# A change to a kernel

A Trainium2 kernel in raw Bass. Each change is traced through the code before it is run; then its result is given, and at the end why.

## The inputs

From the reference program:

~~~python
kernel_name = 'mk_cond_seq_d2_seqx_r4_13ce27'
~~~

The reference program's inputs, by name, type and shape:

~~~text
x: float32 [16, 256, 256]
cond_1024: float32 [16, 256]
mask_BxSxSx11_ik0: int32 [16, 256, 256, 11]
L0_cond_W_self: float32 [256, 512]
L0_cond_b_self: float32 [256]
L0_cond_w_bias: float32 [11]
L0_cond_b_bias: float32 []
L0_cond_Wq: float32 [2, 256, 256]
L0_cond_bq: float32 [2, 256]
L0_cond_Wk: float32 [2, 256, 256]
L0_cond_bk: float32 [2, 256]
L0_cond_Wout: float32 [2, 16, 16, 256]
L0_cond_bout: float32 [2, 256]
L1_cond_mat_qkv_w: float32 [768, 256]
L1_cond_q_bias: float32 [256]
L1_cond_v_bias: float32 [256]
L1_cond_scale_mul: float32 [1, 16, 1, 1]
L1_cond_proj_w: float32 [256, 256]
L1_cond_proj_b: float32 [256]
L1_cond_ada_w: float32 [1536, 256]
L1_cond_ada_b: float32 [1536]
L1_cond_fc1_w: float32 [1024, 256]
L1_cond_fc1_b: float32 [1024]
L1_cond_fc2_w: float32 [256, 1024]
L1_cond_fc2_b: float32 [256]
~~~

## The kernel

This version passes the check below. Parts that the changes do not touch are left out, as marked.

~~~python
from contextlib import ExitStack
import concourse.bass as bass
from concourse import mybir
from concourse.alu_op_type import AluOpType as ALU
F32 = mybir.dt.float32
BF16 = mybir.dt.bfloat16
F32R = mybir.dt.float32r
I32 = mybir.dt.int32
ACT = mybir.ActivationFunctionType
AX_X = mybir.AxisListType.X
P = 128
B, N, F = 16, 256, 256
T = N // P
C2 = F // P
H, HD = 16, 16
HT = P // HD
M, L = 20, 11
G4 = 4 * M
DFF = 1024
# ... lines 20 to 29 left out
def ge(eng, sem, value):
    if not isinstance(value, int) or value > 0:
# ... lines 32 to 44 left out
def following(f):
    return None if f is None or (isinstance(f, int) and f == B - 1) else f + 1
def build(nc, t):
    with ExitStack() as top:
        def alloc(scope, name, shape, dt=F32):
            return scope.enter_context(nc.sbuf_tensor(name, shape, dt))
        def sems(scope, *names):
            return [scope.enter_context(nc.semaphore(n)) for n in names]
        ps = top.enter_context(nc.psum_tensor("ps", [P, 8, 512], F32))
        x_res = alloc(top, "x_res", [P, B * T, F])
# ... lines 55 to 59 left out
        zero = alloc(top, "zero", [P, 1])
        head_of_row = alloc(top, "head_of_row", [P, HT])
        w_qkv = alloc(top, "w_qkv", [P, C2, 3 * F])
        w_proj = alloc(top, "w_proj", [P, C2, F])
        w_fc1 = alloc(top, "w_fc1", [P, C2, DFF])
        w_fc2 = alloc(top, "w_fc2", [P, DFF // P, F])
        ada = alloc(top, "ada", [P, 6 * C2, B])
        bias_qk = alloc(top, "bias_qk", [P, 2 * F])
        b_v = alloc(top, "b_v", [P, C2])
        b_proj = alloc(top, "b_proj", [P, C2])
        b_fc1 = alloc(top, "b_fc1", [P, DFF // P])
        b_fc2 = alloc(top, "b_fc2", [P, C2])
        head_scale = alloc(top, "head_scale", [P, H])
        late_weights, = sems(top, "late_weights")
        LATE = 9 * 16
        with ExitStack() as graph:
            w_x = alloc(graph, "w_x", [P, C2, F])
            w_q = alloc(graph, "w_q", [P, 2, C2, F])
            b_self = alloc(graph, "b_self", [P, C2])
            b_q = alloc(graph, "b_q", [P, 2, C2])
            b_out = alloc(graph, "b_out", [P, 2, C2])
            b_out_sum = alloc(graph, "b_out_sum", [P, C2])
            w_label = alloc(graph, "w_label", [P, L])
            b_label = alloc(graph, "b_label", [P, 1])
# ... lines 84 to 89 stand in the diff
            with ExitStack() as setup:
                w_c = alloc(setup, "w_c", [P, C2, F])
# ... lines 92 to 101 stand in the diff
                nz20 = alloc(setup, "nz20", [P, B * M])
# ... lines 103 to 114 stand in the diff
                    sp.dma_start(condT[:], t["condT"].rearrange("(k p) b -> p k b", p=P)).then_inc(first_in, 16)
                    sp.dma_start(w_c[:], t["w_selfT"][F:2 * F, :].rearrange("(k p) n -> p k n", p=P)).then_inc(first_in, 16)
                    sp.dma_start(w_x[:], t["w_selfT"][0:F, :].rearrange("(k p) n -> p k n", p=P)).then_inc(first_in, 16)
                    for k in range(C2):
                        sp.dma_start(x20[:, k, :].rearrange("p (b m) -> p b m", m=M),
                                     t["xT"][k * P:(k + 1) * P, :].rearrange("p (b n) -> p b n", b=B)[:, :, 0:M]
                                     ).then_inc(first_in, 16)
                    sp.dma_start(w_k[:], t["w_kT"].rearrange("d (k p) n -> p d k n", p=P)).then_inc(kv_in, 16)
                    sp.dma_start(w_o[:], t["w_oT"].rearrange("d (k p) n -> p d k n", p=P)).then_inc(kv_in, 16)
                    sp.dma_start(w_q[:], t["w_qT"].rearrange("d (k p) n -> p d k n", p=P)).then_inc(kv_in, 16)
                    sp.dma_start(w_ada[:], t["w_adaT"].rearrange("(k p) n -> p k n", p=P)).then_inc(ada_in, 16)
# ... lines 126 to 131 stand in the diff
                def _(pool):
                    nc.gpsimd.memset(ident[:], 0.0).then_inc(chain, 1)
                    nc.gpsimd.memset(head_of_row[:], 1.0).then_inc(chain, 1)
                    nc.gpsimd.memset(ones[:], 1.0).then_inc(consts_set, 1)
                    nc.gpsimd.memset(neg_half[:], -0.5).then_inc(consts_set, 1)
                    nc.gpsimd.memset(ln_eps[:], LN_EPS).then_inc(consts_set, 1)
                    nc.gpsimd.memset(zero[:], 0.0).then_inc(consts_set, 1)
                    pool.wait_ge(chain, 2)
                    nc.gpsimd.affine_select(out=ident[:], in_=ident[:], compare_op=ALU.not_equal, fill=1.0, base=0,
                                            pattern=[[-1, P]], channel_multiplier=1).then_inc(consts_set, 1)
                    nc.gpsimd.affine_select(out=head_of_row[:], in_=head_of_row[:], compare_op=ALU.is_ge, fill=0.0,
                                            base=0, pattern=[[-HD, HT]], channel_multiplier=1).then_inc(chain, 1)
                    pool.wait_ge(chain, 3)
                    nc.gpsimd.affine_select(out=head_of_row[:], in_=head_of_row[:], compare_op=ALU.is_ge, fill=0.0,
                                            base=HD - 1, pattern=[[HD, HT]], channel_multiplier=-1).then_inc(consts_set, 1)
                    pool.wait_ge(consts_set, 5)
                    nc.gpsimd.tensor_copy(ident_b[:], ident[:]).then_inc(consts_set, 1)
                @block.scalar
                def _(act):
                    for dst, src in ((b_self, t["b_self"]), (b_ada, t["b_ada"])):
                        act.dma_start(dst[:], src).then_inc(small_in, 16)
                    for dst, src in ((b_k, t["b_k"]), (b_q, t["b_q"]), (b_out, t["b_out"])):
                        act.dma_start(dst[:], src).then_inc(small_in, 16)
                    act.dma_start(w_label[:], t["w_label"].partition_broadcast(P)).then_inc(small_in, 16)
                    act.dma_start(b_label[:], t["b_label"].partition_broadcast(P)).then_inc(small_in, 16)
                    act.dma_start(scale_in[:], t["scale_mul"].partition_broadcast(P)).then_inc(small_in, 16)
# ... lines 158 to 168 stand in the diff
                    for c in range(2 * C2):
                        act.wait_ge(kv_mm, 2 * c + 1)
                        nc.scalar.activation(k_all[:, c, :], ps[:, 4, 0:B * M], ACT.Identity,
                                             bias=b_k[:, c // C2, c % C2:c % C2 + 1]).then_inc(kv_out, 1)
                        act.wait_ge(kv_mm, 2 * c + 2)
                        nc.scalar.activation(v_all[:, c, :], ps[:, 5, 0:B * M], ACT.Copy).then_inc(kv_out, 1)
                @block.vector
                def _(dve):
                    nc.vector.memset(bias_qk[:, F:2 * F], 0.0).then_inc(late_weights, 16)
                    dve.wait_ge(small_in, 9 * 16)
                    dve.wait_ge(chain, 3)
                    nc.vector.tensor_scalar(scale_in[:], scale_in[:], MAX_SCALE_MUL, None, ALU.min).then_inc(chain, 1)
                    nc.vector.tensor_scalar(b_q[:], b_q[:], float(HD) ** -0.5, None, ALU.mult).then_inc(chain, 1)
                    nc.vector.tensor_tensor(b_out_sum[:], b_out[:, 0, :], b_out[:, 1, :], ALU.add).then_inc(chain, 1)
                    dve.wait_ge(exp_made, 1)
                    nc.vector.tensor_scalar(sig[:], exp_neg[:], 1.0, None, ALU.add).then_inc(sig_made, 1)
                    dve.wait_ge(sig_made, 1)
                    nc.vector.reciprocal(sig[:], sig[:]).then_inc(sig_made, 1)
                    dve.wait_ge(sig_made, 2)
                    nc.vector.tensor_tensor(silu[:], condT[:], sig[:], ALU.mult).then_inc(silu_made, 1)
                    dve.wait_ge(cond_mm, 1)
                    nc.vector.tensor_copy(q_cond[:], ps[:, 0, 0:C2 * B].rearrange("p (k b) -> p k b", b=B)).then_inc(cond_out, 1)
                    dve.wait_ge(sum20_mm, 1)
                    nc.vector.tensor_scalar(nz20[:], ps[:, 1, 0:B * M], 0.0, None, ALU.not_equal).then_inc(nz_made, 1)
                    dve.wait_ge(nz_made, 1)
                    dve.wait_ge(cond_out, 1)
                    for k in range(C2):
                        nc.vector.tensor_tensor(cond20[:, k, :].rearrange("p (b m) -> p b m", m=M),
                                                nz20[:].rearrange("p (b m) -> p b m", m=M),
                                                q_cond[:, k, :].unsqueeze(2).broadcast_to([P, B, M]), ALU.mult).then_inc(cond20_made, 1)
                    dve.wait_ge(cond20_made, C2)
                    dve.wait_ge(feat20_mm, 1)
# ... lines 201 to 211 stand in the diff
                    for f in range(C2):
                        for k in range(C2):
                            mm = nc.tensor.matmul(ps[:, 0, f * B:(f + 1) * B], w_c[:, k, f * P:(f + 1) * P], condT[:, k, :],
                                                  start=(k == 0), stop=(k == C2 - 1))
                    mm.then_inc(cond_mm, 1)
                    pe.wait_ge(consts_set, 7)
                    for k in range(C2):
                        mm = nc.tensor.matmul(ps[:, 1, 0:B * M], ones[:], x20[:, k, :], start=(k == 0), stop=(k == C2 - 1))
                    mm.then_inc(sum20_mm, 1)
                    for f in range(C2):
                        for k in range(C2):
                            mm = nc.tensor.matmul(ps[:, 2 + f, 0:B * M], w_x[:, k, f * P:(f + 1) * P], x20[:, k, :],
                                                  start=(k == 0), stop=(k == C2 - 1))
                    mm.then_inc(feat20_mm, 1)
                    pe.wait_ge(kv_in, 48)
                    pe.wait_ge(feat20_made, C2)
                    for c in range(2 * C2):
                        d, f = c // C2, c % C2
                        for bank, w in ((4, w_k), (5, w_o)):
                            ge(pe, kv_out, 2 * c + bank - 5)
                            for k in range(C2):
# ... lines 233 to 248 stand in the diff
                x_res=x_res, ident=ident, ident_b=ident_b, neg_half=neg_half, ln_eps=ln_eps, zero=zero, w_qkv=w_qkv, w_proj=w_proj, ada=ada,
                bias_qk=bias_qk, b_v=b_v, b_proj=b_proj, head_scale=head_scale, late_weights=late_weights, LATE=LATE))
        with ExitStack() as ffn:
            ffn_block(nc, ffn, t, alloc, sems, ps, dict(
                x_res=x_res, ident=ident, neg_half=neg_half, ln_eps=ln_eps, zero=zero, w_fc1=w_fc1, w_fc2=w_fc2, ada=ada, b_fc1=b_fc1, b_fc2=b_fc2))
def halves(ps, bank):
    return ps[:, bank, :].rearrange("p (a n) -> p a n", a=2)
def graph_block(nc, scope, t, alloc, sems, ps, g):
    x_res, ident, ones, head_of_row = g["x_res"], g["ident"], g["ones"], g["head_of_row"]
    w_x, w_q, b_self, b_q, b_out_sum = g["w_x"], g["w_q"], g["b_self"], g["b_q"], g["b_out_sum"]
# ... lines 259 to 264 stand in the diff
    no_edge = alloc(scope, "no_edge", [P, E2])
    label_bias = alloc(scope, "label_bias", [P, E2])
    edge_bias = alloc(scope, "edge_bias", [P, 2, T, 2, M])
    nz = alloc(scope, "nz", [P, N])
    cond = alloc(scope, "cond", [P, C2, N])
    qT = alloc(scope, "qT", [P, 2, 2, C2, N])
    k_blocks = alloc(scope, "k_blocks", [P, 2, 2 * C2, HT, M])
    v_masked = alloc(scope, "v_masked", [P, 2 * C2, HT, M])
    v_blocks = alloc(scope, "v_blocks", [G4, 2, H // 2, 64])
    scores = alloc(scope, "scores", [P, 2, 2, T, H, M])
    row_max = alloc(scope, "row_max", [P, 2, T, H])
    total = alloc(scope, "row_sum", [P, 2, T, H])
    inverse = alloc(scope, "row_inverse", [P, 2, T, H])
    weightT = alloc(scope, "weightT", [G4, 2, T, 4, P])
    outT = alloc(scope, "outT", [P, C2, N])
# ... lines 280 to 291 stand in the diff
    def _(sp):
        def turn(f, b, c, par):
            if f is not None and not (isinstance(f, int) and f == 0):
                ge(sp, feat_mm, f - 1)
                sp.dma_start(xT[:, par], t["xT"][:, bass.ds(f * N, N)].rearrange("(k p) n -> p k n", p=P)).then_inc(xT_in[par], 16)
                ge(sp, lab_w, f - 1)
                ge(sp, cnt_made, f - 1)
                sp.dma_start(adj[:, par].rearrange("p (t e) -> p t e", t=T),
                             t["adj"][bass.ds(f * N, N), :].rearrange("(t p) e -> p t e", p=P)).then_inc(adj_in[par], 16)
            if b is not None:
                ge(sp, x_made, b - 1)
                sp.dma_start(x_in[:, 1 - par], t["x"][bass.ds(b * N, N), :].rearrange("(t p) f -> p t f", p=P)
                             ).then_inc(x_arrived[1 - par], 16)
        turns(turn, sp, 3)
    @block.gpsimd
    def _(pool):
        own = head_of_row[:].unsqueeze(2).broadcast_to([P, HT, M])
        def shift(b, par, d):
            pool.wait_ge(max_made, 2 * b + d + 1)
            nc.gpsimd.tensor_tensor(scores[:, par, d], scores[:, par, d], row_max[:, d].unsqueeze(3).broadcast_to([P, T, H, M]),
                                    ALU.subtract).then_inc(shifted, 1)
        def normalise(b, par, d):
            pool.wait_ge(rec_made, 2 * b + d + 1)
            nc.gpsimd.tensor_tensor(scores[:, par, d], scores[:, par, d], inverse[:, d].unsqueeze(3).broadcast_to([P, T, H, M]),
                                    ALU.mult).then_inc(norm_made, 1)
        def turn(f, b, c, par):
            if b is not None:
                shift(b, 1 - par, 0)
            if f is not None:
                ge(pool, aff_mm, 2 * (f - 1))
                for k in range(2 * C2):
                    nc.gpsimd.tensor_tensor(k_blocks[:, par, k], k_all[:, k, bass.ds(f * M, M)].unsqueeze(1).broadcast_to([P, HT, M]),
# ... lines 324 to 326 left out
            if f is not None:
                ge(pool, vt_mm, 2 * f)
                for k in range(2 * C2):
                    nc.gpsimd.tensor_tensor(v_masked[:, k], v_all[:, k, bass.ds(f * M, M)].unsqueeze(1).broadcast_to([P, HT, M]),
# ... lines 331 to 336 left out
    def _(act):
        def exponentials(b, par, d):
            act.wait_ge(shifted, 2 * b + d + 1)
            nc.scalar.activation(scores[:, par, d], scores[:, par, d], ACT.Exp).then_inc(exp_made, 1)
# ... lines 341 to 345 left out
        def take_weights(c, d):
            act.wait_ge(wT_mm, 2 * c + d + 1)
            ge(act, pv_mm, c)
            nc.scalar.activation(weightT[:, d], ps[0:G4, 6:8, :].rearrange("p t (c n) -> p t c n", c=4),
                                 ACT.Copy).then_inc(wT_out, 1)
        def turn(f, b, c, par):
            if f is not None:
                act.wait_ge(nz_made, f + 1)
                ge(act, feat_out, f)
                for k in range(C2):
                    nc.scalar.activation(cond[:, k, :], nz[:], ACT.Identity, bias=b_self[:, k:k + 1],
                                         scale=q_cond[:, k, bass.ds(f, 1)]).then_inc(cond_made, 1)
# ... lines 358 to 362 left out
            if b is not None:
                exponentials(b, 1 - par, 0)
                act.wait_ge(vt_mm, 2 * b + 2)
                ge(act, pv_mm, b - 1)
# ... lines 367 to 374 left out
    def _(dve):
        def raw_scores(b, par, d):
            dve.wait_ge(edge_made, b + 1)
            dve.wait_ge(aff_mm, 2 * b + d + 1)
            ge(dve, wT_mm, 2 * (b - 2) + d + 1)
            for tt in range(T):
                nc.vector.tensor_tensor(
                    scores[:, par, d, tt], ps[:, 4 + tt, 0:H * M].rearrange("p (h m) -> p h m", m=M),
                    edge_bias[:, par, tt, d, :].unsqueeze(1).broadcast_to([P, H, M]), ALU.add).then_inc(aff_out, 1)
# ... lines 384 to 389 left out
        def features(f):
            dve.wait_ge(feat_mm, f + 1)
            dve.wait_ge(cond_made, C2 * (f + 1))
            nc.vector.tensor_tensor(feat_at(f), halves(ps, 1), cond[:], ALU.add).then_inc(feat_out, 1)
        def label_products(f, par):
            dve.wait_ge(adj_in[par], loads(f, par))
            edges = adj[:, par].rearrange("p (e l) -> p e l", l=L)
            nc.vector.tensor_reduce(count[:], edges, AX_X, ALU.add).then_inc(cnt_made, 1)
            nc.vector.tensor_tensor(weighted[:].rearrange("p (e l) -> p e l", l=L), edges,
                                    w_label[:].unsqueeze(1).broadcast_to([P, E2, L]), ALU.mult).then_inc(lab_w, 1)
        def label_sums(f, par):
            dve.wait_ge(cnt_made, f + 1)
            nc.vector.tensor_scalar(no_edge[:], count[:], 0.0, NEG, ALU.is_le, ALU.mult).then_inc(neg_made, 1)
            dve.wait_ge(lab_w, f + 1)
            nc.vector.tensor_reduce(label_bias[:], weighted[:].rearrange("p (e l) -> p e l", l=L), AX_X,
                                    ALU.add).then_inc(lab_made, 1)
        def edge_biases(f, par):
            dve.wait_ge(neg_made, f + 1)
            dve.wait_ge(lab_made, f + 1)
            nc.vector.scalar_tensor_tensor(out=edge_bias[:, par].rearrange("p t d m -> p (t d m)"), in0=label_bias[:],
                                           scalar=b_label[:, 0:1], in1=no_edge[:], op0=ALU.add, op1=ALU.add).then_inc(edge_made, 1)
        def sums(b, par, d):
            dve.wait_ge(exp_made, 2 * b + d + 1)
            nc.vector.tensor_reduce(total[:, d], scores[:, par, d], AX_X, ALU.add).then_inc(sum_made, 1)
            dve.wait_ge(sum_made, 2 * b + d + 1)
            nc.vector.reciprocal(inverse[:, d], total[:, d]).then_inc(rec_made, 1)
        def take_output(c):
            dve.wait_ge(pv_mm, c + 1)
            ge(dve, out_mm, c)
            for k in range(C2):
                nc.vector.scalar_tensor_tensor(out=outT[:, k, :], in0=halves(ps, 1)[:, k, :], scalar=b_out_sum[:, k:k + 1],
                                               in1=feat_at(c)[:, k, :], op0=ALU.add, op1=ALU.add).then_inc(outT_made, 1)
        def residual(c, par):
            dve.wait_ge(out_mm, c + 1)
            dve.wait_ge(x_arrived[par], loads(c, par))
            dve.wait_ge(outT_made, C2 * (c + 1))
# ... lines 426 to 431 stand in the diff
                features(f)
            if b is not None:
                raw_scores(b, 1 - par, 0)
            if f is not None:
                label_products(f, par)
            if b is not None:
                raw_scores(b, 1 - par, 1)
            if c is not None:
                take_output(c)
            if b is not None:
                sums(b, 1 - par, 0)
            if f is not None:
                label_sums(f, par)
            if b is not None:
                sums(b, 1 - par, 1)
            if f is not None:
# ... lines 448 to 453 stand in the diff
        def raw_scores(b, par, d):
            pe.wait_ge(q_out, 4 * b + 2 * d + 2)
            pe.wait_ge(kb_made, 2 * C2 * (b + 1))
            ge(pe, aff_out, T * (2 * b + d))
            if d == 0:
                pe.wait_ge(nz_made, B if following(b) is None else b + 2)
                pe.wait_ge(vm_made, 2 * C2 * (b + 1))
                ge(pe, x_made, b - 1)
            else:
                pe.wait_ge(vt_mm, 2 * b + 1)
            for tt in range(T):
                for k in range(C2):
                    mm = nc.tensor.matmul(ps[:, 4 + tt, k * HT * M:(k + 1) * HT * M], qT[:, par, d, k, tt * P:(tt + 1) * P],
                                          k_blocks[:, par, C2 * d + k].rearrange("p h m -> p (h m)"), start=True, stop=True)
            mm.then_inc(aff_mm, 1)
        def row_sums(f, par):
            pe.wait_ge(xT_in[par], loads(f, par))
            ge(pe, aff_out, 2 * T * (f - 1))
            for k in range(C2):
                mm = nc.tensor.matmul(halves(ps, 4)[:, 0, :], ones[:], xT[:, par, k, :], start=(k == 0), stop=(k == C2 - 1))
            mm.then_inc(sums_mm, 1)
        def features(f, par):
            ge(pe, outT_made, C2 * (f - 2))
            for m in range(C2):
                for k in range(C2):
                    mm = nc.tensor.matmul(halves(ps, 1)[:, m, :], w_x[:, k, m * P:(m + 1) * P], xT[:, par, k, :],
                                          start=(k == 0), stop=(k == C2 - 1))
            mm.then_inc(feat_mm, 1)
        def queries(f, d):
            pe.wait_ge(feat_out, f + 1)
            ge(pe, q_out, 2 * C2 * f)
            for m in range(C2):
                for k in range(C2):
                    mm = nc.tensor.matmul(halves(ps, 2 + d)[:, m, :], w_q[:, d, k, m * P:(m + 1) * P], feat_at(f)[:, k, :],
                                          start=(k == 0), stop=(k == C2 - 1))
            mm.then_inc(q_mm, 1)
        def values_transposed(b, j):
            for k in range(2 * C2):
                o = (2 * k + j) * 64
                mm = nc.tensor.transpose(ps[0:G4, 0, o:o + 64],
# ... lines 494 to 500 stand in the diff
                for k in range(4):
                    mm = nc.tensor.transpose(ps[0:G4, 6 + tt, k * P:(k + 1) * P],
                                             scores[:, par, d, tt, 4 * k:4 * k + 4].rearrange("p h m -> p (h m)"), ident[:])
            mm.then_inc(wT_mm, 1)
        def output_channels(c, par, fronts):
            pe.wait_ge(wT_out, 2 * c + 2)
            pe.wait_ge(feat_out, fronts)
            pe.wait_ge(vb_made, c + 1)
            for m in range(C2):
                for d in range(2):
                    for j in range(2):
                        mm = nc.tensor.matmul(halves(ps, 1)[64 * j:64 * j + 64, m, :], v_blocks[:, par, 2 * (C2 * d + m) + j, :],
                                              weightT[:, d, :, 2 * m + j, :], start=(d == 0), stop=(d == 1))
            mm.then_inc(pv_mm, 1)
        def output_tokens(c, backs):
            pe.wait_ge(outT_made, C2 * (c + 1))
            pe.wait_ge(vb_made, backs)
            for tt in range(T):
                for k in range(C2):
                    mm = nc.tensor.transpose(ps[:, 0, (C2 * tt + k) * P:(C2 * tt + k + 1) * P], outT[:, k, tt * P:(tt + 1) * P],
                                             ident[:])
            mm.then_inc(out_mm, 1)
        def turn(f, b, c, par):
# ... lines 524 to 529 stand in the diff
                raw_scores(b, 1 - par, 0)
                values_transposed(b, 0)
            if c is not None:
                weights_of(c, par, 1)
            if f is not None:
                queries(f, 0)
            if b is not None:
                raw_scores(b, 1 - par, 1)
                values_transposed(b, 1)
            if c is not None:
                output_channels(c, par, B if f is None else f + 1)
            if f is not None:
                queries(f, 1)
            if c is not None:
                output_tokens(c, B if b is None else b + 1)
        turns(turn, pe, 3)
def norm_stats(nc, x_res, b, stats, stats_made):
    for tt in range(T):
        nc.vector.bn_stats(stats[:, tt, :], x_res[:, bass.ds(b * T + tt, 1), :].rearrange("p a f -> p (a f)")).then_inc(stats_made, 1)
def norm_moments(nc, stats, mean_var, mv_made):
    for tt in range(T):
        nc.vector.bn_aggr(mean_var[:, tt, :], stats[:, tt, :]).then_inc(mv_made, 1)
def norm_root(pool, nc, b, mean_var, g, var_eps, rstd, mv_made, eps_made, rstd_made):
    pool.wait_ge(mv_made, T * (b + 1))
    nc.gpsimd.tensor_tensor(var_eps[:], mean_var[:, :, 1], g["ln_eps"][:, 0:T], ALU.add).then_inc(eps_made, 1)
    pool.wait_ge(eps_made, b + 1)
    nc.gpsimd.tensor_tensor(rstd[:], var_eps[:], g["neg_half"][:, 0:T], ALU.pow).then_inc(rstd_made, 1)
def attention_block(nc, scope, t, alloc, sems, ps, g):
    x_res, ident, ident_b = g["x_res"], g["ident"], g["ident_b"]
    w_qkv, w_proj, ada, bias_qk = g["w_qkv"], g["w_proj"], g["ada"], g["bias_qk"]
    b_v, b_proj, head_scale = g["b_v"], g["b_proj"], g["head_scale"]
# ... lines 561 to 566 left out
    x_hat = alloc(scope, "x_hat", [P, T, F])
    x1T = alloc(scope, "x1T", [P, 2, C2, N])
    qk = alloc(scope, "qk", [P, T, 2 * F])
    squares = alloc(scope, "squares", [P, T, 2 * F])
# ... lines 571 to 575 left out
    qkn = alloc(scope, "qkn", [P, T, 2 * F])
# ... lines 577 to 586 left out
    o_tok = alloc(scope, "o_tok", [P, T, F])
# ... lines 588 to 590 left out
    (stats_made, mv_made, eps_made, rstd_made, xhat_made, xt_mm, x1_out, qk_mm, qk_out, v_mm, v_out, sq_made, ss_made,
     root_step, qkn_made, qkt_mm, high_made, rest_made, mid_made, low_made, parts_out, stack_in, s_mm, max_made, m_mm, m_out,
     m_low_in, m_high_in, st_mm, exp_made, pv_mm, os_out, otok_mm, den_made, otok_made, ot_mm, ot_out, proj_mm, proj_out,
     res_mm, res_made, ones_set, gated_bias) = sems(
# ... lines 595 to 615 left out
    def _(sp):
        def max_row(b, par, i):
            sp.wait_ge(m_out, 2 * b + i + 1)
            sp.dma_start(q_stack[KROWS:KROWS + 1, par, HT * i:HT * (i + 1)], neg_maxT[:, i, :]).then_inc(m_row_in[i], 16)
        def turn(f, b, c, d, par):
            if c is not None:
                max_row(c, par, 1)
            if f is not None:
                ge(sp, stack_in, f * (9 * 16))
                for part, made in enumerate((high_made, mid_made, low_made)):
                    for w in range(2):
                        sp.wait_ge(made, 2 * f + w + 1)
                        sp.dma_start(parts_dram[w, :, part], parts[:, w, part]).then_inc(parts_out, 16)
            if b is not None:
                max_row(b, 1 - par, 0)
            if f is not None:
                sp.wait_ge(parts_out, 6 * 16 * (f + 1))
                ge(sp, st_mm, f * 8 - 8)
# ... lines 634 to 637 left out
                for slot, part in enumerate(Q_PARTS):
                    sp.dma_start(rows(q_stack, slot, 1), whole(0, part, 1)).then_inc(stack_in, 16)
                for slot, n in ((0, 3), (3, 2), (5, 1)):
                    sp.dma_start(rows(k_stack, slot, n), whole(1, 0, n)).then_inc(stack_in, 16)
        turns(turn, sp, 4)
# ... lines 643 to 655 left out
    def _(act):
        def shift_scale(n, par):
            act.wait_ge(xt_mm, n + 1)
            ge(act, v_mm, n - 1)
            for k in range(C2):
                nc.scalar.activation(x1T[:, par, k, :], halves(ps, 1)[:, k, :], ACT.Identity,
                                     bias=ada[:, 4 * C2 + k, bass.ds(n, 1)],
                                     scale=ada[:, 2 * C2 + k, bass.ds(n, 1)]).then_inc(x1_out, 1)
# ... lines 664 to 667 left out
        def take_v(b, par):
            act.wait_ge(v_mm, b + 1)
            ge(act, pv_mm, 4 * (b - 1))
            if isinstance(b, int):
# ... lines 672 to 678 left out
        def probabilities(c, s):
            act.wait_ge(st_mm, 8 * c + s + 1)
            ge(act, pv_mm, 4 * c + s // 2 - 1)
            nc.scalar.activation(probsT[:, s % 4, :], ps[:, 6:8, :].rearrange("p a n -> p (a n)"),
                                 ACT.Exp).then_inc(exp_made, 1)
        def take_sums(c, i):
            act.wait_ge(pv_mm, 4 * c + 2 * i + 2)
            ge(act, otok_mm, c)
            nc.scalar.activation(o_sumsT[:, i, :], ps[:, 2, :], ACT.Copy).then_inc(os_out, 1)
        def add_bias_v(d):
            act.wait_ge(ot_mm, d + 1)
            ge(act, proj_mm, d)
            for k in range(C2):
                nc.scalar.activation(oT[:, k, :], halves(ps, 0)[:, k, :], ACT.Identity, bias=b_v[:, k:k + 1]).then_inc(ot_out, 1)
        def gate(d):
            act.wait_ge(proj_mm, d + 1)
            ge(act, res_mm, d)
            if isinstance(d, int):
                ge(act, gated_bias, C2)
            for k in range(C2):
                nc.scalar.activation(projT[:, k, :], halves(ps, 1)[:, k, :], ACT.Identity, bias=b_gated[:, k, bass.ds(d, 1)],
                                     scale=ada[:, k, bass.ds(d, 1)]).then_inc(proj_out, 1)
# ... lines 701 to 734 left out
    def _(dve):
# ... lines 736 to 741 left out
        def take_qk(f, tt):
            dve.wait_ge(qk_mm, T * f + tt + 1)
            ge(dve, sq_made, T * f)
            nc.vector.tensor_tensor(qk[:, tt, :], ps[:, tt, :], bias_qk[:], ALU.add).then_inc(qk_out, 1)
# ... lines 746 to 749 left out
        def sum_squares(f, tt):
            dve.wait_ge(sq_made, T * f + tt + 1)
            nc.vector.tensor_reduce(sum_sq[:, tt * 2 * H:(tt + 1) * 2 * H], squares[:, tt].rearrange("p (h d) -> p h d", d=HD), AX_X,
                                    ALU.add).then_inc(ss_made, 1)
        def first_guess(f):
# ... lines 755 to 758 left out
            link(f, 4, nc.vector.tensor_scalar(root[1][:].bitcast(I32), root[0][:].bitcast(I32), -1.0, SEED, ALU.mult, ALU.add))
        def newton(f, n):
# ... lines 761 to 763 left out
            link(f, 3 * n + 7, nc.vector.scalar_tensor_tensor(out=new[:], in0=root_err[:], scalar=1.5, in1=old[:],
                                                              op0=ALU.add, op1=ALU.mult))
# ... lines 766 to 796 left out
        def residual(d):
            dve.wait_ge(res_mm, d + 1)
            x = x_res[:, bass.ds(d * T, T), :].rearrange("p t f -> p (t f)")
            nc.vector.tensor_tensor(x, ps[:, 0, :], x, ALU.add).then_inc(res_made, 1)
# ... lines 801 to 806 left out
        dve.wait_ge(g["late_weights"], g["LATE"])
        for k in range(C2):
            nc.vector.tensor_scalar(b_gated[:, k, :], ada[:, k, :], b_proj[:, k:k + 1], None, ALU.mult).then_inc(gated_bias, 1)
# ... lines 810 to 844 left out
    def _(pe):
        pe.wait_ge(g["late_weights"], g["LATE"])
# ... lines 847 to 856 left out
        def make_qk(f, par, tt):
            pe.wait_ge(x1_out, C2 * (f + 1))
            if tt == 0:
                ge(pe, res_made, f - 3)
                if isinstance(f, int):
                    ge(pe, rest_made, 2 * f)
            for k in range(C2):
                mm = nc.tensor.matmul(ps[:, tt, :], x1T[:, par, k, tt * P:(tt + 1) * P], w_qkv[:, k, 0:2 * F],
                                      start=(k == 0), stop=(k == C2 - 1))
            mm.then_inc(qk_mm, 1)
        def make_v(b, par, f):
# ... lines 868 to 871 left out
            for tt in range(T):
                for k in range(C2):
                    mm = nc.tensor.matmul(halves(ps, 0)[:, tt, :], x1T[:, par, k, tt * P:(tt + 1) * P], w_qkv[:, k, 2 * F:3 * F],
# ... lines 875 to 897 left out
        def split_qk(f, d):
            pe.wait_ge(qkn_made, f + 1)
            for w in range(2):
# ... lines 901 to 904 left out
                for tt in range(T):
                    for k in range(C2):
                        mm = nc.tensor.transpose(halves(ps, 1 - w)[:, k, tt * P:(tt + 1) * P],
                                                 qkn[:, tt, w * F + k * P:w * F + (k + 1) * P], ident[:])
                mm.then_inc(qkt_mm, 1)
        def col_scores(c, par, s):
            if isinstance(c, int) and c == 0 and s == 0:
# ... lines 912 to 914 left out
            ge(pe, exp_made, 8 * c + s)
# ... lines 916 to 921 left out
        def values(c, par, hg):
            if hg % 2 == 0:
                ge(pe, os_out, 2 * c + hg // 2)
            pe.wait_ge(exp_made, 8 * c + 2 * hg + 2)
# ... lines 926 to 932 left out
            mm.then_inc(pv_mm, 1)
        def output_tokens(d, f):
            pe.wait_ge(os_out, 2 * (d + 1))
            pe.wait_ge(v_out, min(d + 3, B) if isinstance(d, int) else d + 3)
# ... lines 937 to 953 left out
        def project(d, f):
# ... lines 955 to 957 left out
            for m in range(C2):
                for k in range(C2):
                    mm = nc.tensor.matmul(halves(ps, 1)[:, m, :], w_proj[:, k, m * P:(m + 1) * P], oT[:, k, :],
# ... lines 961 to 971 left out
        def turn(f, b, c, d, par):
            for s in range(SLOTS):
# ... lines 974 to 995 left out
                if c is not None and s in VALUES:
                    values(c, par, VALUES.index(s))
# ... lines 998 to 1003 left out
def ffn_block(nc, scope, t, alloc, sems, ps, g):
    x_res, ident, ada = g["x_res"], g["ident"], g["ada"]
    w_fc1, w_fc2, b_fc1, b_fc2 = g["w_fc1"], g["w_fc2"], g["b_fc1"], g["b_fc2"]
# ... lines 1007 to 1020 left out
    x_hat = alloc(scope, "x_hat_f", [P, TT, F])
    w1_parts = [alloc(scope, f"w1_{n}", [P, C2, DFF], F32R) for n in ("high", "low")]
    w2_parts = [alloc(scope, f"w2_{n}", [P, DT, F], F32R) for n in ("high", "low")]
# ... lines 1024 to 1029 left out
    result = alloc(scope, "result", [P, 2, T * F])
    (stats_made, mv_made, eps_made, rstd_made, xhat_made, xt_mm, x2_out, x2_high, x2_low, fc1_mm, gelu_made, h_high, h_low,
     fc2_first, fc2_mm, gated_dve, gated_act, out_mm, result_made, w1_high, w1_low, w2_high, w2_low, b2_made) = sems(
# ... lines 1033 to 1035 left out
    stored = sems(scope, "stored_even", "stored_odd")
# ... lines 1037 to 1044 left out
    def _(sp):
        for b in range(B):
            sp.wait_ge(result_made, b + 1)
            sp.dma_start(t["out"][b * N:(b + 1) * N, :].rearrange("(t p) f -> p t f", p=P),
                         result[:, b % 2, :].rearrange("p (t f) -> p t f", t=T)).then_inc(stored[b % 2], 16)
        for par in range(2):
            sp.wait_ge(stored[par], 16 * (B // 2))
    @block.gpsimd
    def _(pool):
        def root(n):
            pool.wait_ge(mv_made, TT * (n + 1))
            nc.gpsimd.tensor_tensor(var_eps[:], mean_var[:, :, 1], g["ln_eps"][:], ALU.add).then_inc(eps_made, 1)
# ... lines 1057 to 1069 left out
    def _(act):
        def shift_scale(n):
            act.wait_ge(xt_mm, n + 1)
            ge(act, x2_low, C2 * n)
            for k in range(C2):
                for h in range(2):
                    b = 2 * n + h
                    nc.scalar.activation(half(x2T[:, k, :], h), half(ps[:, XT_BANK + k, :], h), ACT.Identity,
                                         bias=ada[:, 5 * C2 + k, b:b + 1], scale=ada[:, 3 * C2 + k, b:b + 1]).then_inc(x2_out, 1)
        def gate(n):
            act.wait_ge(fc2_mm, DT * (n + 1))
            ge(act, out_mm, 2 * n)
            if n == 0:
                act.wait_ge(b2_made, 1)
            for h in range(2):
                b = 2 * n + h
                nc.scalar.activation(half(outT[:, 1, :], h), half(ps[:, FC2_BANK + 1, :], h), ACT.Identity,
                                     bias=b2_gated[:, b:b + 1], scale=ada[:, C2 + 1, b:b + 1]).then_inc(gated_act, 1)
        def w1_up(c):
            nc.scalar.activation(w1_chunk(w1_parts[0], c), w1_chunk(w_fc1, c), ACT.Copy).then_inc(w1_high, 1)
        def w2_up(c):
            nc.scalar.activation(w2_chunk(w2_parts[0], c), w2_chunk(w_fc2, c), ACT.Copy).then_inc(w2_high, 1)
# ... lines 1092 to 1094 left out
        for s in range(STEPS):
# ... lines 1096 to 1098 left out
            nc.scalar.activation(hidden[:, s % RAW, :], ps[:, s % FC1_BANKS, :], ACT.Gelu, bias=b_fc1[:, m:m + 1]).then_inc(gelu_made, 1)
# ... lines 1100 to 1118 left out
    def _(dve):
# ... lines 1120 to 1132 left out
        def w1_down(c):
            dve.wait_ge(w1_high, c + 1)
            nc.vector.tensor_tensor(w1_chunk(w1_parts[1], c), w1_chunk(w_fc1, c), w1_chunk(w1_parts[0], c),
                                    ALU.subtract).then_inc(w1_low, 1)
        def w2_down(c):
            dve.wait_ge(w2_high, c + 1)
            nc.vector.tensor_tensor(w2_chunk(w2_parts[1], c), w2_chunk(w_fc2, c), w2_chunk(w2_parts[0], c),
# ... lines 1140 to 1150 left out
        def gate(n):
            dve.wait_ge(fc2_first, n + 1)
            ge(dve, out_mm, 2 * n)
            for h in range(2):
                b = 2 * n + h
                nc.vector.tensor_scalar(half(outT[:, 0, :], h), half(ps[:, FC2_BANK, :], h), b_fc2[:, 0:1], ada[:, C2, b:b + 1],
                                        ALU.add, ALU.mult).then_inc(gated_dve, 1)
        def add_residual(b):
            dve.wait_ge(out_mm, b + 1)
            ge(dve, stored[b % 2], 16 * (b // 2))
            nc.vector.tensor_tensor(result[:, b % 2, :], ps[:, OUT_BANK, :], x_res[:, b * T:(b + 1) * T, :].rearrange("p t f -> p (t f)"),
                                    ALU.add).then_inc(result_made, 1)
        statistics(0)
        moments(0)
        nc.vector.tensor_scalar(b2_gated[:], ada[:, C2 + 1, :], b_fc2[:, 1:2], None, ALU.mult).then_inc(b2_made, 1)
# ... lines 1166 to 1198 left out
    def _(pe):
# ... lines 1200 to 1237 left out
        def back_to_tokens(b):
# ... lines 1239 to 1245 left out
            mm.then_inc(out_mm, 1)
        norm_transposed(0)
        for s in range(STEPS + LAG):
# ... lines 1249 to 1253 left out
            if m in OUT_AT and 0 < n < PAIRS:
                back_to_tokens(2 * (n - 1) + OUT_AT.index(m))
# ... lines 1256 to 1259 left out
def kernel(x, cond_1024, mask_BxSxSx11_ik0, L0_cond_W_self, L0_cond_b_self, L0_cond_w_bias, L0_cond_b_bias, L0_cond_Wq,
# ... lines 1261 to 1269 left out
    flat = np.asarray(x).reshape(B * N, F)
    mask = np.asarray(mask_BxSxSx11_ik0)
    adj = np.stack([mask[:, :, :M, :], np.swapaxes(mask[:, :M, :, :], 1, 2)], axis=2)
    arrays = {
        "x": flat, "xT": flat.T, "adj": adj.reshape(B * N, 2 * M * L), "condT": np.asarray(cond_1024).T,
        "w_selfT": np.asarray(L0_cond_W_self).T, "b_self": columns(L0_cond_b_self),
        "w_label": L0_cond_w_bias, "b_label": np.asarray(L0_cond_b_bias).reshape(1),
        "w_qT": np.swapaxes(L0_cond_Wq, 1, 2), "b_q": columns(L0_cond_bq), "w_kT": np.swapaxes(L0_cond_Wk, 1, 2), "b_k": columns(L0_cond_bk),
        "w_oT": np.swapaxes(np.asarray(L0_cond_Wout).reshape(2, F, F), 1, 2), "b_out": columns(L0_cond_bout),
        "w_qkvT": np.asarray(L1_cond_mat_qkv_w).T, "b_qkv_q": L1_cond_q_bias, "b_v": columns(L1_cond_v_bias),
        "scale_mul": np.asarray(L1_cond_scale_mul).reshape(H), "w_projT": np.asarray(L1_cond_proj_w).T,
        "b_proj": columns(L1_cond_proj_b), "w_adaT": np.asarray(L1_cond_ada_w).T, "b_ada": columns(L1_cond_ada_b),
        "w_fc1T": np.asarray(L1_cond_fc1_w).T, "b_fc1": columns(L1_cond_fc1_b), "w_fc2T": np.asarray(L1_cond_fc2_w).T,
        "b_fc2": columns(L1_cond_fc2_b),
# ... lines 1284 to 1290 left out
    tensors["out"] = nc.dram_tensor("out_x", (B * N, F), F32, kind="ExternalOutput").ap()
    build(nc, tensors)
    ran = run_bass_kernel_spmd(nc, [sent], core_ids=[0])
    return ran.results[0]["out_x"].reshape(B, N, F)
~~~

## The check

Each version is built for the chip and then run in the instruction-level simulator with its race detector on. The run must end, and the outputs must be finite and agree with the reference within bounds. A version can fail by a data race, a semaphore race, a deadlock, NaN or inf, wrong values, a read of memory that it has not written, or a refusal by the build. The simulator fills memory that was never written with NaN and refuses most reads of bytes that still belong to an earlier tile.

## Change 1, to the kernel above

~~~diff
--- before.py
+++ after.py
@@ -84,6 +84,10 @@
             q_cond = alloc(graph, "q_cond", [P, C2, B])
             k_all = alloc(graph, "k_all", [P, 2 * C2, B * M])
             v_all = alloc(graph, "v_all", [P, 2 * C2, B * M])
+            w_ada = alloc(graph, "w_ada", [P, C2, 6 * F])
+            b_ada = alloc(graph, "b_ada", [P, 6 * C2])
+            silu = alloc(graph, "silu", [P, C2, B])
+            ada_in, = sems(graph, "ada_in")
             xT = alloc(graph, "xT", [P, 2, C2, N])
             adj = alloc(graph, "adj", [P, 2, T * 2 * M * L], I32)
             xT_in, adj_in = (sems(graph, f"{n}_even", f"{n}_odd") for n in ("xT_in", "adj_in"))
@@ -92,10 +96,7 @@
                 w_k = alloc(setup, "w_k", [P, 2, C2, F])
                 w_o = alloc(setup, "w_o", [P, 2, C2, F])
                 b_k = alloc(setup, "b_k", [P, 2, C2])
-                w_ada = alloc(setup, "w_ada", [P, C2, 6 * F])
-                b_ada = alloc(setup, "b_ada", [P, 6 * C2])
                 condT = alloc(setup, "condT", [P, C2, B])
-                silu = alloc(setup, "silu", [P, C2, B])
                 exp_neg = alloc(setup, "exp_neg", [P, C2, B])
                 sig = alloc(setup, "sig", [P, C2, B])
                 x20 = alloc(setup, "x20", [P, C2, B * M])
@@ -103,12 +104,12 @@
                 cond20 = alloc(setup, "cond20", [P, C2, B * M])
                 feat20 = alloc(setup, "feat20", [P, C2, B * M])
                 scale_in = alloc(setup, "scale_in", [P, H])
-                (consts_set, first_in, ada_in, kv_in, small_in, exp_made, sig_made, silu_made, cond_mm,
+                (consts_set, first_in, kv_in, small_in, exp_made, sig_made, silu_made, cond_mm,
                  cond_out, sum20_mm, nz_made, cond20_made, feat20_mm, feat20_made, kv_mm, kv_out,
-                 ada_mm, ada_out, chain) = sems(
-                    setup, "consts_set", "first_in", "ada_in", "kv_in", "small_in", "exp_made", "sig_made",
+                 chain) = sems(
+                    setup, "consts_set", "first_in", "kv_in", "small_in", "exp_made", "sig_made",
                     "silu_made", "cond_mm", "cond_out", "sum20_mm", "nz_made", "cond20_made",
-                    "feat20_mm", "feat20_made", "kv_mm", "kv_out", "ada_mm", "ada_out", "setup_chain")
+                    "feat20_mm", "feat20_made", "kv_mm", "kv_out", "setup_chain")
                 block = setup.enter_context(nc.Block())
                 @block.sync
                 def _(sp):
@@ -126,6 +127,11 @@
                     sp.dma_start(xT[:, 0], t["xT"][:, 0:N].rearrange("(k p) n -> p k n", p=P)).then_inc(xT_in[0], 16)
                     sp.dma_start(adj[:, 0].rearrange("p (t e) -> p t e", t=T),
                                  t["adj"][0:N, :].rearrange("(t p) e -> p t e", p=P)).then_inc(adj_in[0], 16)
+                    for dst, src in ((w_qkv, t["w_qkvT"]), (w_proj, t["w_projT"]), (w_fc1, t["w_fc1T"]),
+                                     (w_fc2, t["w_fc2T"])):
+                        sp.dma_start(dst[:], src.rearrange("(k p) n -> p k n", p=P)).then_inc(late_weights, 16)
+                    for dst, src in ((b_v, t["b_v"]), (b_proj, t["b_proj"]), (b_fc1, t["b_fc1"]), (b_fc2, t["b_fc2"])):
+                        sp.dma_start(dst[:], src).then_inc(late_weights, 16)
                     sp.wait_ge(kv_in, 48)
                     sp.wait_ge(small_in, 9 * 16)
                 @block.gpsimd
@@ -158,11 +164,6 @@
                     act.dma_start(bias_qk[:, 0:F], t["b_qkv_q"].partition_broadcast(P)).then_inc(small_in, 16)
                     act.wait_ge(first_in, 80)
                     nc.scalar.activation(exp_neg[:], condT[:], ACT.Exp, scale=-1.0).then_inc(exp_made, 1)
-                    for dst, src in ((w_qkv, t["w_qkvT"]), (w_proj, t["w_projT"]), (w_fc1, t["w_fc1T"]),
-                                     (w_fc2, t["w_fc2T"])):
-                        act.dma_start(dst[:], src.rearrange("(k p) n -> p k n", p=P)).then_inc(late_weights, 16)
-                    for dst, src in ((b_v, t["b_v"]), (b_proj, t["b_proj"]), (b_fc1, t["b_fc1"]), (b_fc2, t["b_fc2"])):
-                        act.dma_start(dst[:], src).then_inc(late_weights, 16)
                     act.wait_ge(small_in, 9 * 16)
                     act.wait_ge(chain, 4)
                     nc.scalar.activation(head_scale[:], scale_in[:], ACT.Exp).then_inc(exp_made, 1)
@@ -201,11 +202,6 @@
                     for k in range(C2):
                         nc.vector.scalar_tensor_tensor(out=feat20[:, k, :], in0=ps[:, 2 + k, 0:B * M], scalar=b_self[:, k:k + 1],
                                                        in1=cond20[:, k, :], op0=ALU.add, op1=ALU.add).then_inc(feat20_made, 1)
-                    dve.wait_ge(ada_mm, 1)
-                    for j in range(6 * C2):
-                        scaled = 2 * C2 <= j < 4 * C2
-                        nc.vector.tensor_scalar(ada[:, j, :], ps[:, 6, j * B:(j + 1) * B], b_ada[:, j:j + 1],
-                                                1.0 if scaled else 0.0, ALU.add, ALU.add).then_inc(ada_out, 1)
                 @block.tensor
                 def _(pe):
                     pe.wait_ge(first_in, 80)
@@ -233,16 +229,9 @@
                                 mm = nc.tensor.matmul(ps[:, bank, 0:B * M], w[:, d, k, f * P:(f + 1) * P], feat20[:, k, :],
                                                       start=(k == 0), stop=(k == C2 - 1))
                             mm.then_inc(kv_mm, 1)
-                    pe.wait_ge(ada_in, 16)
-                    pe.wait_ge(silu_made, 1)
-                    for j in range(6 * C2):
-                        for k in range(C2):
-                            mm = nc.tensor.matmul(ps[:, 6, j * B:(j + 1) * B], w_ada[:, k, j * P:(j + 1) * P], silu[:, k, :],
-                                                  start=(k == 0), stop=(k == C2 - 1))
-                    mm.then_inc(ada_mm, 1)
             graph_block(nc, graph, t, alloc, sems, ps, dict(
                 x_res=x_res, ident=ident, ones=ones, head_of_row=head_of_row, w_x=w_x, w_q=w_q, b_self=b_self, b_q=b_q,
-                b_out_sum=b_out_sum, w_label=w_label, b_label=b_label, q_cond=q_cond, k_all=k_all, v_all=v_all, xT=xT, adj=adj,
+                b_out_sum=b_out_sum, w_label=w_label, b_label=b_label, q_cond=q_cond, k_all=k_all, v_all=v_all, xT=xT, adj=adj, ada=ada, w_ada=w_ada, b_ada=b_ada, silu=silu, ada_in=ada_in,
                 xT_in=xT_in, adj_in=adj_in))
         with ExitStack() as attention:
             attention_block(nc, attention, t, alloc, sems, ps, dict(
@@ -259,6 +248,7 @@
     w_label, b_label, q_cond, k_all, v_all = g["w_label"], g["b_label"], g["q_cond"], g["k_all"], g["v_all"]
     E2 = T * 2 * M
     xT, adj, xT_in, adj_in = g["xT"], g["adj"], g["xT_in"], g["adj_in"]
+    ada, w_ada, b_ada, silu, ada_in = g["ada"], g["w_ada"], g["b_ada"], g["silu"], g["ada_in"]
     x_in = alloc(scope, "x_in", [P, 2, T, F])
     weighted = alloc(scope, "weighted", [P, E2 * L])
     count = alloc(scope, "count", [P, E2])
@@ -280,12 +270,13 @@
     x_arrived = sems(scope, "x_in_arrived_even", "x_in_arrived_odd")
     (sums_mm, nz_made, cond_made, feat_mm, feat_out, q_mm, q_out, kb_made, vm_made, vt_mm,
      vb_made, cnt_made, lab_w, lab_made, neg_made, edge_made, aff_mm, aff_out, max_made, shifted, exp_made,
-     sum_made, rec_made, norm_made, wT_mm, wT_out, pv_mm, outT_made, out_mm, x_made) = sems(
+     sum_made, rec_made, norm_made, wT_mm, wT_out, pv_mm, outT_made, out_mm, x_made, ada_mm, ada_out) = sems(
         scope, "sums_mm", "nz_made_g", "cond_made", "feat_mm", "feat_out", "q_mm", "q_out",
         "kb_made", "vm_made", "vt_mm", "vb_made", "cnt_made", "lab_w", "lab_made", "neg_made", "edge_made",
         "aff_mm", "aff_out", "max_made", "shifted", "exp_made_g", "sum_made", "rec_made", "norm_made", "wT_mm", "wT_out",
-        "pv_mm", "outT_made", "out_mm", "x_made")
+        "pv_mm", "outT_made", "out_mm", "x_made", "ada_mm", "ada_out")
     block = scope.enter_context(nc.Block())
+    ADA_AT = (0, 1)
     def feat_at(b):
         return x_res[:, bass.ds(b * T, T), :]
     @block.sync
@@ -426,6 +417,12 @@
             nc.vector.scalar_tensor_tensor(
                 out=x_res[:, bass.ds(c * T, T), :].rearrange("p t f -> p (t f)"), in0=ps[:, 0, :], scalar=0.0,
                 in1=x_in[:, par].rearrange("p t f -> p (t f)"), op0=ALU.max, op1=ALU.add).then_inc(x_made, 1)
+        def take_ada(i):
+            dve.wait_ge(ada_mm, i + 1)
+            for j in range(3 * C2 * i, 3 * C2 * (i + 1)):
+                scaled = 2 * C2 <= j < 4 * C2
+                nc.vector.tensor_scalar(ada[:, j, :], ps[:, 6 + i, j * B:(j + 1) * B], b_ada[:, j:j + 1],
+                                        1.0 if scaled else 0.0, ALU.add, ALU.add).then_inc(ada_out, 1)
         def turn(f, b, c, par):
             if f is not None:
                 nonzero(f)
@@ -448,6 +445,8 @@
                 edge_biases(f, par)
             if c is not None:
                 residual(c, par)
+            if isinstance(f, int) and f in ADA_AT:
+                take_ada(ADA_AT.index(f))
         turns(turn, dve, 3)
     @block.tensor
     def _(pe):
@@ -494,7 +493,17 @@
                                          v_masked[64 * j:64 * j + 64, k, 4 * j:4 * j + 4].rearrange("p h m -> p (h m)"),
                                          ident[64 * j:64 * j + 64, 64 * j:64 * j + 64])
             mm.then_inc(vt_mm, 1)
+        def modulations(i):
+            if i == 0:
+                pe.wait_ge(ada_in, 16)
+            for j in range(3 * C2 * i, 3 * C2 * (i + 1)):
+                for k in range(C2):
+                    mm = nc.tensor.matmul(ps[:, 6 + i, j * B:(j + 1) * B], w_ada[:, k, j * P:(j + 1) * P], silu[:, k, :],
+                                          start=(k == 0), stop=(k == C2 - 1))
+            mm.then_inc(ada_mm, 1)
         def weights_of(c, par, d):
+            if isinstance(c, int) and c == 0 and d == 0:
+                pe.wait_ge(ada_out, 6 * C2)
             pe.wait_ge(norm_made, 2 * c + d + 1)
             ge(pe, wT_out, 2 * c + d)
             for tt in range(T):
@@ -524,6 +533,8 @@
             if f is not None:
                 row_sums(f, par)
                 features(f, par)
+            if isinstance(f, int) and f in ADA_AT:
+                modulations(ADA_AT.index(f))
             if c is not None:
                 weights_of(c, par, 0)
             if b is not None:
~~~

### Trace

1. The hunks in order.
 - Hunk 1: `w_ada`, `b_ada`, `silu` and semaphore `ada_in` are allocated in `graph`.
 - Hunks 2 and 3: those names leave `setup`, and `ada_mm` and `ada_out` leave its semaphore list.
 - Hunks 4 and 5: eight `late_weights` loads move from the ACT queue to the SP queue.
 - Hunks 6 and 7: the setup DVE loses its `ada` writes, and the setup PE loses the modulation matmuls on bank 6 with the waits on `ada_in` and `silu_made`.
 - Hunks 8 and 9: the new names go through the dict into `graph_block`.
 - Hunk 10: `ada_mm`, `ada_out` and `ADA_AT = (0, 1)` appear.
 - Hunks 11 and 12: DVE gets `take_ada`, called at the end of turns f=0 and f=1.
 - Hunks 13 and 14: PE gets `modulations` on banks 6 and 7, plus a wait on `ada_out` in `weights_of`.

2. Space. `w_ada` takes 2·1536·4 = 12288 B, `silu` 128 B and `b_ada` 48 B, now live beside the `graph_block` tiles. The top tiles are about 61 KB: x_res 32768, w_qkv 6144, w_proj 2048, w_fc1 8192, w_fc2 8192, bias_qk 2048, ada 768 and small ones. The graph tiles come to about 40 KB with the new ones. The `graph_block` tiles are about 53.5 KB, of which scores take 10240, qT 8192, weightT 8192 and k_blocks 5120. The sum is near 155 KB. The Trainium skill's SBUF page gives about 208 KiB usable, so even the few unseen tiles leave ample room.

3. The late loads. Do the counts still meet `LATE = 9 * 16`? Four weight loads and four bias loads give 8·16 = 128. The DVE memset of `bias_qk[:, F:2 * F]` gives 16 more, for 144. The readers wait for the full 144 in `dve.wait_ge(g["late_weights"], g["LATE"])` and the same line on PE. A partial count from several DMAs in flight would prove nothing, but here the wait is for the whole sum. The destinations are top-scope tiles, so leaving `setup` frees none of them. The SP waits after these issues are for other semaphores and cannot block on them.

4. `b_ada`. ACT loads it with `small_in`. The nine loads are b_self, b_ada, b_k, b_q, b_out, w_label, b_label, scale_in and bias_qk. SP, ACT and DVE all wait for `9 * 16` inside setup. DVE is the later reader and has itself waited, so the bytes have landed.

5. `w_ada`. SP issues it with `ada_in` in setup, and nobody waits there. Could its bytes or its semaphore be reused before it lands? Both now live in `graph`. The first reader is PE in `modulations(0)`, behind `pe.wait_ge(ada_in, 16)`. One DMA gives exactly 16. `modulations(1)` follows on the same engine, after that wait.

6. `silu`. DVE writes it with `.then_inc(silu_made, 1)`, and the PE wait on that count is gone. What orders the write with the new PE read? The reader is in another `nc.Block()`. The printed program frees all the setup tiles and semaphores at that boundary and allocates `x_in`, `qT` and the rest in the same room. It also hands `q_cond`, `k_all` and `v_all` across, and the last `kv_out` increments have no waiter inside setup. So the boundary has to join the engines for the printed program to be ordered at all. The Trainium skill does not describe the boundary, so some doubt remains here. `silu` sits early in the DVE stream, before waits on `cond20_made` and `feat20_mm`, and PE's last setup matmuls wait for `feat20_made`, issued long after it. `silu_made` with no waiter is harmless, since a count that no wait reads cannot be met wrongly.

7. The matmul loops. For i=0, `range(0, 6)` writes bank 6, columns 0 to 95. For i=1, `range(6, 12)` writes bank 7, columns 96 to 191. Each j is a closed group of k=0 with start and k=1 with stop. A start clears the written bits of the bank but not the data, and finished groups do not accumulate again, so their values stay. DVE reads `ps[:, 6 + i, j * B:(j + 1) * B]` with the same i and j. The slices of `w_ada` run up to 12·128 = 1536, its full width. `scaled` is true for j = 4..7, which straddles the two parts, and it is computed per j, so the 1.0 goes to the same columns as before. The operands are fp32 SBUF for PE, and PSUM input with an SBUF [P,1] scalar for DVE, all legal.

8. Bank conflicts in turns 0 and 1. While DVE runs `take_ada(0)` on bank 6, PE may already run `modulations(1)`, but that is bank 7. `take_ada(1)` reads bank 7 after `ada_mm` reaches 2. The other printed PE work touches bank 4 (row_sums), 1 (features), 2 and 3 (queries), 4 and 5 (raw_scores) and 0 (values_transposed). Banks 6 and 7 are otherwise used by `weights_of` and ACT's `take_weights`, both of stage c, which starts at turn 2.

9. Turn 2, c=0. PE overwrites bank 6 in `weights_of(0, par, 0)`. Would `norm_made` ≥ 1 be enough? It follows DVE's `sums(0, ·, 0)`, which comes before `take_ada(1)` in turn 1, so for bank 7, which `weights_of` also writes, it would not be. The new line `pe.wait_ge(ada_out, 6 * C2)` asks for 12. `take_ada(0)` gives 6 and `take_ada(1)` gives 6, so the wait covers the last read of both banks.

10. Is that line emitted? It needs c to be a Python int 0 at turn 2, and `turns` is left out. If turn 2 were inside a runtime loop, the guard would be false and the bank read would race. The printed evidence points the other way. `ge(dve, wT_mm, 2 * (b - 2) + d + 1)` at turn 2 has b=1 and gives -1 for d=0. `ge` drops such a value only when it is an int, so the runtime part seems to begin at turn 3 or later. In the four-stage block, `gate` waits for `gated_bias` only where d is an int, which is useful only if turn 3 is static. This supports static turns through the first full one, and therefore f = 0 and 1 as ints too.

11. Cycles. PE turn 0 goes row_sums, features, modulations(0), queries. `modulations(0)` waits only for a DMA. DVE reaches `take_ada(0)` at the end of turn 0 and needs `ada_mm` 1, already issued by then. PE turn 2 waits for DVE to end turn 1. DVE turn 1 needs PE's raw_scores(0, 0) and (0, 1), which are turn 1, and ACT's and Pool's b=0 work. The PE operations it needs all precede `weights_of(0)`. ACT's `take_weights(0)` needs `wT_mm`, but is stage c. No ring forms.

12. Readers of `ada`. Nothing in the graph block reads it, and attention is a later block. PE has already waited for all 12 increments by turn 2, and every later product depends on that PE stream. `w_ada` and `silu` are free for reuse by the same chain, since `ada_out` follows the last modulation matmul.

13. Weighing. No fault follows from the printed lines. The riskiest new access is the `weights_of(0)` write of banks 6 and 7 over DVE's reads, closed by `pe.wait_ge(ada_out, 6 * C2)`. What is left is the unseen `turns` split and the block boundary for `silu`, and a failure through either would be a data race. The forecast is that the version passes.

Verdict before the run: it passes the check (chance of passing: 88 in 100).

### Result

The version passed the check. It also gave the right result on a Trainium2 chip.

## Why change 1 passed

A near version failed with a data race:

~~~text
PsumBankConflict: PSUM bank conflict (core 0): PE WRITE(ps) and the earlier DVE READ(ps) both use PSUM bank 6, partitions 0-31, and nothing orders them: the earlier instruction is DVE instruction #26 and engine PE is only synchronized with DVE instructions through #15.
Prior Instruction I-803 : DVE TensorScalarPtr out=[dt.float32@ada_set+80:[[192, 128], [1, 16]]] in=[dt.float32@ps_set+3152:[[4096, 128], [1, 16]], dt.float32@b_ada_set+5:[[12, 128], [1, 1]], 1] op0=AluOpType.add reverse0=False op1=AluOpType.add reverse1=False apply_transpose=False is_tensor_scalar_addr=False is_scalar_tensor_tensor=False is_tensor_tensor_scan=False negate_second_output=False  update:S[ada_out]++1
[cut]
~~~

From that version to this one:

~~~diff
--- before.py
+++ after.py
@@ -422,5 +422,5 @@
             for j in range(3 * C2 * i, 3 * C2 * (i + 1)):
                 scaled = 2 * C2 <= j < 4 * C2
-                nc.vector.tensor_scalar(ada[:, j, :], ps[:, 6, j * B:(j + 1) * B], b_ada[:, j:j + 1],
+                nc.vector.tensor_scalar(ada[:, j, :], ps[:, 6 + i, j * B:(j + 1) * B], b_ada[:, j:j + 1],
                                         1.0 if scaled else 0.0, ALU.add, ALU.add).then_inc(ada_out, 1)
         def turn(f, b, c, par):
@@ -499,5 +499,5 @@
             for j in range(3 * C2 * i, 3 * C2 * (i + 1)):
                 for k in range(C2):
-                    mm = nc.tensor.matmul(ps[:, 6, j * B:(j + 1) * B], w_ada[:, k, j * P:(j + 1) * P], silu[:, k, :],
+                    mm = nc.tensor.matmul(ps[:, 6 + i, j * B:(j + 1) * B], w_ada[:, k, j * P:(j + 1) * P], silu[:, k, :],
                                           start=(k == 0), stop=(k == C2 - 1))
             mm.then_inc(ada_mm, 1)
~~~

The tightest place is turn 1. PE starts `modulations(1)` with no wait of its own, since `ada_in` is awaited only for `i == 0`. PE's earlier DVE waits, such as `feat_out` in `queries(0, 0)`, come before `take_ada(0)` in DVE's order. `ps[:, 6 + i, ...]` keeps this safe by sending the second half to bank 7 while DVE still reads bank 6.

The near version had `ps[:, 6, ...]` in both places. Its message names a DVE read at `ps_set+3152`. That is 6·512 + 80, with `b_ada_set+5` and `ada_set+80`, so it is j = 5, the last read of `take_ada(0)`. PE was synchronized only through DVE #15 and the read is #26. The PE writer is not printed, but is likely the first matmul of `modulations(1)`, at column 96 of the same bank.

Disjoint columns do not help. The rule comes from the message and from the Trainium skill's PSUM page: two engines on one bank and quadrant need an order.

The next PE writers of banks 6 and 7, in `weights_of`, are held by `pe.wait_ge(ada_out, 6 * C2)`, which is 12 = 6 + 6. Removing that wait is not run.

The trace in hindsight. The forecast was right. Step 8 decided it, by setting `take_ada(0)` on bank 6 against `modulations(1)` on bank 7; step 9 closed the later reuse with the count of 12.

Step 1 is false in its numbering: "Hunks 13 and 14". The diff has 13 hunks; the dict change is in hunk 7, the unpacking is hunk 8, `ADA_AT` is in hunk 9, the DVE part is 10 and 11, the PE part 12 and 13. No conclusion rests on that.

Step 10 inferred static early turns from lines around the left-out `turns`, and step 6 inferred that the block boundary joins the engines. The pass settles both doubts for this program in the simulator, and the chip run gave the right result.

To carry over. When work on one engine is split into parts that another engine drains, check whether the next part's first PSUM write waits for the previous part's last read. If it does not, the parts need different banks or different quadrants, because different columns of one bank and quadrant are not enough.
